# A change to a kernel

A Trainium2 kernel in raw Bass. Each change is traced through the code before it is run; then its result is given, and at the end why.

## The inputs

From the reference program:

~~~python
kernel_name = 'mk_perceiver_d4_seqx_r4_8d9d63'
~~~

The reference program's inputs, by name, type and shape:

~~~text
x: float32 [16, 64, 256]
ctx_1024: float32 [16, 1601, 256]
mask_Bx1x1xS2_fk0: float32 [16, 1, 1, 1601]
mask_BxS2_ik0: int32 [16, 1601]
L0_xattn_Wq: float32 [256, 256]
L0_xattn_bq: float32 [256]
L0_xattn_Wk: float32 [256, 256]
L0_xattn_bk: float32 [256]
L0_xattn_Wv: float32 [256, 256]
L0_xattn_bv: float32 [256]
L0_xattn_Wo: float32 [256, 256]
L0_xattn_bo: float32 [256]
L0_attn_qkv_w: float32 [768, 256]
L0_attn_proj_w: float32 [256, 256]
L0_attn_proj_b: float32 [256]
L0_attn_slopes: float32 [16]
L0_ffn_gate_w: float32 [64, 256]
L0_ffn_gate_bias: float32 [64]
L0_ffn_Wg: float32 [64, 176, 256]
L0_ffn_Wu: float32 [64, 176, 256]
L0_ffn_Wd: float32 [64, 256, 176]
L0_ffn_Sg: float32 [352, 256]
L0_ffn_Su: float32 [352, 256]
L0_ffn_Sd: float32 [256, 352]
L1_xattn_Wq: float32 [256, 256]
L1_xattn_bq: float32 [256]
L1_xattn_Wk: float32 [256, 256]
L1_xattn_bk: float32 [256]
L1_xattn_Wv: float32 [256, 256]
L1_xattn_bv: float32 [256]
L1_xattn_Wo: float32 [256, 256]
L1_xattn_bo: float32 [256]
L1_attn_Wq: float32 [256, 1024]
L1_attn_Wk: float32 [256, 1024]
L1_attn_Wv: float32 [256, 1024]
L1_attn_Wo: float32 [1024, 256]
L1_ffn_fast_b: float32 [16, 16]
L1_ffn_w_fc: float32 [1024, 256]
L1_ffn_w_proj: float32 [256, 1024]
L1_ffn_u: float32 [1024, 16]
L1_ffn_v: float32 [16, 256]
L1_ffn_gate: float32 []
L2_xattn_Wq: float32 [256, 256]
L2_xattn_bq: float32 [256]
L2_xattn_Wk: float32 [256, 256]
L2_xattn_bk: float32 [256]
L2_xattn_Wv: float32 [256, 256]
L2_xattn_bv: float32 [256]
L2_xattn_Wh: float32 [256, 256]
L2_xattn_bh: float32 [256]
L2_attn_lower_bound: float32 [256]
L2_attn_W_in: float32 [256, 768]
L2_attn_b_in: float32 [768]
L2_attn_W_out: float32 [256, 256]
L2_attn_b_out: float32 [256]
L2_attn_gamma: float32 [256]
L2_attn_beta: float32 [256]
L2_ffn_router_w: float32 [256, 14]
L2_ffn_w1: float32 [14, 256, 512]
L2_ffn_b1: float32 [14, 512]
L2_ffn_w2: float32 [14, 512, 256]
L2_ffn_b2: float32 [14, 256]
L3_xattn_Wq: float32 [256, 256]
L3_xattn_bq: float32 [256]
L3_xattn_Wk: float32 [256, 256]
L3_xattn_bk: float32 [256]
L3_xattn_Wv: float32 [256, 256]
L3_xattn_bv: float32 [256]
L3_xattn_Wo: float32 [256, 256]
L3_xattn_bo: float32 [256]
L3_attn_Wq: float32 [256, 256]
L3_attn_bq: float32 [256]
L3_attn_Wk: float32 [256, 256]
L3_attn_bk: float32 [256]
L3_attn_Wv: float32 [256, 256]
L3_attn_bv: float32 [256]
L3_ffn_W1: float32 [1024, 256]
L3_ffn_b1: float32 [1024]
L3_ffn_W2: float32 [256, 1024]
L3_ffn_b2: float32 [256]
L3_ffn_scale: float32 []
~~~

## The kernel

This version passes the check below. Parts that the changes do not touch are left out, as marked.

~~~python
from contextlib import ExitStack, contextmanager
import numpy as np
import concourse.bass as bass
from concourse import mybir
F32 = mybir.dt.float32
I32 = mybir.dt.int32
F32R = mybir.dt.float32r
ALU = mybir.AluOpType
ACT = mybir.ActivationFunctionType
AX = mybir.AxisListType
P = 128
B, S, D = 16, 64, 256
TOK = B * S
TILES = TOK // P
KC = D // P
HALF = 512
CTX = 1601
HEADS = 16
PAIRS = HEADS // 2
KEY_TILES = -(-CTX // P)
LAST_KEYS = CTX - (KEY_TILES - 1) * P
# ... lines 22 to 54 left out
    def bank(self, i):
        return self.ps[i // 2][:, (i % 2) * 512:(i % 2) * 512 + 512]
# ... lines 57 to 71 left out
def norm(net, tag, src, gamma=None, beta=None):
    nc, d = net.nc, net.dram
    with ExitStack() as mem, stage(nc, "chain stats_ready std_ready xn_ready turned taken cols") as (
# ... lines 75 to 100 left out
        def _(act):
# ... lines 102 to 105 left out
            for t in range(TILES):
                act.wait_ge(turned, t + 1)
                for c in range(KC):
                    kw = dict(scale=gb[:, c:c + 1], bias=gb[:, KC + c:KC + c + 1]) if gamma else {}
                    fn = ACT.Identity if gamma else ACT.Copy
# ... lines 111 to 121 left out
def project(net, tag, w, bias, chunks=KC, extra=None, src=None, w_sb=None, out=None):
# ... lines 123 to 158 left out
def query_stacks(net, tag, wq, bq, mask, q_rows, m_rows):
    nc, d = net.nc, net.dram
    with ExitStack() as mem, stage(nc, "w_in m_in full q_full q_high q_low m_full m_high m_low stored") as (
# ... lines 162 to 170 left out
            sp.dma_start(w[:], d[wq].rearrange("(c p) n -> p c n", p=P)).then_inc(w_in, 16)
            sp.dma_start(col[:], d[bq]).then_inc(w_in, 16)
            if mask:
                sp.dma_start(m[:].bitcast(I32) if mask == "mask_int" else m[:], d[mask]).then_inc(m_in, 16)
            stores = 0
            if mask:
                sp.wait_ge(m_high, 1)
                sp.wait_ge(m_low, 1)
                sp.dma_start(m_rows, m_parts[:].bitcast(F32)).then_inc(stored, 16)
                stores += 1
            for part in (0, 1, 2):
                sp.wait_ge(q_low if part == 2 else q_high, KC)
                for c in range(KC):
                    for j in range(4):
                        sp.dma_start(q_rows[32 * part:32 * part + 32, 4 * c + j, :],
                                     parts[32 * j:32 * j + 32, part // 2, c, :].bitcast(F32)).then_inc(stored, 16)
                        stores += 1
            sp.wait_ge(stored, 16 * stores)
        @block.tensor
        def _(pe):
            pe.wait_ge(w_in, 32)
            for c in range(KC):
                for h in range(2):
                    for k in range(KC):
                        last = nc.tensor.matmul(net.bank(2 * c + h), w[:, k, c * P:(c + 1) * P],
                                                net.xnT[:, k, h * HALF:(h + 1) * HALF], start=(k == 0), stop=(k == KC - 1))
                last.then_inc(full, 1)
        @block.vector
        def _(dve):
            if mask:
                dve.wait_ge(m_in, 16)
                if mask == "mask_f32":
                    nc.vector.tensor_scalar(m[:], m[:], -1e9, None, ALU.mult).then_inc(m_full, 1)
                else:
                    nc.vector.tensor_scalar(m[:], m[:].bitcast(I32), 0.0, -3e38, ALU.is_equal, ALU.mult).then_inc(m_full, 1)
                dve.wait_ge(m_high, 1)
                nc.vector.tensor_tensor(m_parts[:, 1], m[:], m_parts[:, 0], ALU.subtract).then_inc(m_low, 1)
            dve.wait_ge(w_in, 32)
            for c in range(KC):
                dve.wait_ge(full, c + 1)
                nc.vector.tensor_scalar(q[:, c], net.ps[c][:], col[:, c:c + 1], 0.25, ALU.add, ALU.mult).then_inc(q_full, 1)
            for c in range(KC):
                dve.wait_ge(q_high, c + 1)
                nc.vector.tensor_tensor(parts[:, 1, c], q[:, c], parts[:, 0, c], ALU.subtract).then_inc(q_low, 1)
        @block.scalar
        def _(act):
            if mask:
                act.wait_ge(m_full, 1)
                nc.scalar.activation(m_parts[:, 0], m[:], ACT.Copy).then_inc(m_high, 1)
            for c in range(KC):
                act.wait_ge(q_full, c + 1)
                nc.scalar.activation(parts[:, 0, c], q[:, c], ACT.Copy).then_inc(q_high, 1)
def cross_attention(net, tag, wk, bk, wv, bv, q_rows, m_rows):
    nc, d = net.nc, net.dram
    USES = 8 + 2 * PAIRS
    ROWS = 98 if m_rows is not None else 96
    STACKED = 16 * (12 + (m_rows is not None))
    SPLIT = 1024
    PART = [(0, SPLIT), (SPLIT, CTX)]
    EVEN = CTX + CTX % 2
    MID = SPLIT + (EVEN - SPLIT) // 4 * 2
    EDGE = HALF - (MID - SPLIT)
# ... lines 233 to 251 stand in the diff
        ctxT = net.sb(tag + "_ctx", [P, 2, KC, CTX], ctx=mem)
        kh = net.sb(tag + "_kh", [P, CTX], F32R, ctx=mem)
        kl = net.sb(tag + "_kl", [P, CTX], F32R, ctx=mem)
        stack = net.sb(tag + "_ks", [P, PAIRS, EVEN], F32R, ctx=mem)
        v = net.sb(tag + "_v", [P, 2, KEY_TILES, D], ctx=mem)
        prob = net.sb(tag + "_p", [P, RING, CTX], ctx=mem)
        probT = net.sb(tag + "_pT", [P, 2, KEY_TILES, P], ctx=mem)
        qs = net.sb(tag + "_qs", [P, 2, PAIRS, S], F32R, ctx=mem)
        qb = net.sb(tag + "_q", [P, 2, PAIRS, 2, S], F32R, ctx=mem)
        part_max = net.sb(tag + "_mx", [P, RING, 2], ctx=mem)
        negmax = net.sb(tag + "_nm", [P, RING], ctx=mem)
        sums = net.sb(tag + "_sum", [P, RING], ctx=mem)
# ... lines 264 to 273 stand in the diff
            if c:
                return base(b)
            return 0 if isinstance(b, int) and b == 0 else base(b) - 6
        def v_use(b):
            return base(b) + 6
        def score_use(b, hp):
            last = isinstance(b, int) and b == B - 1
            return base(b) + 2 * hp + (2 if hp < 2 else 6 if hp < 6 or last else 8)
        def batches(eng, one):
            with eng.Fori(0, B // 2 - 1) as i:
                one(i, 0, False)
                one(i, 1, False)
            one(B // 2 - 1, 0, False)
            one(B // 2 - 1, 1, True)
        def following(i, u):
            return (i, 1) if u == 0 else (i + 1, 0)
        @block.sync
        def _(sp):
            for n, w in enumerate((wk, wv)):
                sp.dma_start(wts[:, n], d[w].rearrange("(c p) n -> p c n", p=P)).then_inc(w_in, 16)
            sp.dma_start(col[:], d[bk]).then_inc(bias_in, 16)
            sp.dma_start(bvb[:], spread(d[bv], (P, D))).then_inc(bias_in, 16)
            def load_context(b, u):
                sp.dma_start(ctxT[:, u], d["ctxT"][bass.ds(b, 1)].rearrange("o c p n -> p (o c) n")).then_inc(ctx_in[u], 16)
            def load_queries(b, u):
                sp.dma_start(qs[0:96, u].bitcast(F32), q_rows[:, :, bass.ds(b * S, S)]).then_inc(q_in[u], 16)
            def stack_keys(b, c):
                sp.wait_ge(k_low, 4 * b + 2 * c + 2)
                for part, src in enumerate((kh, kl, kh)):
                    for j in range(4):
                        sp.dma_start(stack[32 * part:32 * part + 32, 4 * c + j, 0:CTX].bitcast(F32),
                                     src[32 * j:32 * j + 32, :].bitcast(F32)).then_inc(stack_in[c], 16)
                if m_rows is not None:
                    rows = m_rows[bass.ds(b, 1)].rearrange("o r n -> r o n")
                    sp.dma_start(stack[96:98, 4 * c:4 * c + 4, 0:CTX].bitcast(F32), spread(rows, (2, 4, CTX))).then_inc(stack_in[c], 16)
            def one(i, u, last):
                b = 2 * i + u
                if not isinstance(b, int):
                    sp.wait_ge(slot_full, v_use(b) + 4)
                    load_context(b + 2, u)
                    load_queries(b + 2, u)
                if not last:
                    stack_keys(b + 1, 0)
                    stack_keys(b + 1, 1)
            for b in range(2):
                load_context(b, b)
                load_queries(b, b)
            stack_keys(0, 0)
            stack_keys(0, 1)
            batches(sp, one)
        @block.tensor
        def _(pe):
            pe.wait_ge(w_in, 32)
            pe.wait_ge(ones_set, (EVEN > CTX) + (m_rows is not None))
            def start_use(use, h):
                pe.wait_ge(slot_free[h], use // 2 + 1)
                return slots[h]
            def project_k(i, u, c):
                b = 2 * i + u
                if c == 0:
                    pe.wait_ge(ctx_in[u], i * 16 + 16)
                for h, (lo, hi) in enumerate(PART):
                    slot = start_use(k_use(b, c), h)
                    for a in range(lo, hi, HALF):
                        z = min(a + HALF, hi)
                        for k in range(KC):
                            last = nc.tensor.matmul(slot[:, a - lo:z - lo], wts[:, 0, k, c * P:(c + 1) * P],
                                                    ctxT[:, u, k, a:z], start=(k == 0), stop=(k == KC - 1))
                    last.then_inc(slot_full, 1)
            def project_v(i, u):
                b = 2 * i + u
                for g, (lo, hi) in enumerate(GROUPS):
                    slot = start_use(v_use(b) + g // 2 * 2, g % 2)
                    for t in range(lo, hi):
                        n = P if t < KEY_TILES - 1 else LAST_KEYS
                        for k in range(KC):
                            last = nc.tensor.matmul(slot[0:n, (t - lo) * D:(t - lo + 1) * D],
                                                    ctxT[:, u, k, t * P:t * P + n], wts[:, 1, k, :],
                                                    start=(k == 0), stop=(k == KC - 1))
                    last.then_inc(slot_full, 1)
            def scores(i, u, hp):
                b = 2 * i + u
                if hp == 0:
                    pe.wait_ge(q_ready, b * 2 + 2)
                if hp in (0, 4):
                    pe.wait_ge(stack_in[hp // 4], STACKED * (b + 1))
                for h, (lo, hi) in enumerate(PART):
                    slot = start_use(score_use(b, hp), h)
                    for a, z, at in SCORE_BLOCKS[h]:
                        last = nc.tensor.matmul(slot[:, at:at + z - a], qb[0:ROWS, u, hp], stack[0:ROWS, hp, a:z],
                                                start=True, stop=True)
# ... lines 365 to 385 stand in the diff
                for t in range(KEY_TILES):
                    n = P if t < KEY_TILES - 1 else LAST_KEYS
                    last = nc.tensor.matmul(outs[u][32 * j:32 * j + 32, c * P:(c + 1) * P],
                                            v[0:n, u, t, hp * 32:(hp + 1) * 32], probT[0:n, hp % 2, t, :],
                                            start=(t == 0), stop=(t == KEY_TILES - 1))
                last.then_inc(pv_done, 1)
# ... lines 392 to 409 stand in the diff
            project_k(0, 0, 0)
            project_k(0, 0, 1)
            scores(0, 0, 0)
            scores(0, 0, 1)
            project_v(0, 0)
            batches(pe, one)
        @block.vector
        def _(dve):
            dve.sem_inc(slot_free0, 1)
# ... lines 419 to 424 stand in the diff
            dve.wait_ge(bias_in, 32)
            def take_q(i, u):
                b = 2 * i + u
                dve.wait_ge(q_in[u], i * 16 + 16)
                for e in range(2):
                    nc.vector.tensor_scalar(qb[0:96, u, :, e, :], qs[0:96, u], net.parity[0:96, 12 + e:13 + e], None,
                                            ALU.mult).then_inc(q_ready, 1)
            def low_k(i, u, c):
                b = 2 * i + u
                for h, (lo, hi) in enumerate(PART):
                    dve.wait_ge(k_high, 4 * b + 2 * c + h + 1)
                    nc.vector.scalar_tensor_tensor(kl[:, lo:hi], slots[h][:, 0:hi - lo], col[:, c:c + 1], kh[:, lo:hi],
                                                   ALU.add, ALU.subtract).then_inc(slot_free[h], 1)
                    dve.wait_ge(slot_free[h], k_use(b, c) // 2 + 2)
                    dve.sem_inc(k_low, 1)
            def take_v(i, u):
                b = 2 * i + u
                for g, (lo, hi) in enumerate(GROUPS):
                    n = P if g < 3 else LAST_KEYS
                    dve.wait_ge(slot_full, v_use(b) + g + 1)
                    nc.vector.tensor_tensor(
                        v[0:n, u, lo:hi, :], slots[g % 2][0:n, 0:(hi - lo) * D].rearrange("p (t f) -> p t f", f=D),
                        spread(bvb[0:n, :].unsqueeze(1), (n, hi - lo, D)), ALU.add).then_inc(slot_free[g % 2], 1)
            def take_scores(i, u, hp):
                b, s = 2 * i + u, hp % RING
                dve.wait_ge(turn_full, b * 4 * PAIRS + 4 * hp + 4)
                for h, (lo, hi) in enumerate(PART):
                    dve.wait_ge(slot_full, score_use(b, hp) + h + 1)
                    nc.vector.tensor_scalar(prob[:, s, lo:hi], slots[h][:, SCORE_AT[h]:SCORE_AT[h] + hi - lo], 0.0, None,
                                            ALU.add, ALU.max, accum_out=part_max[:, s, h:h + 1]).then_inc(slot_free[h], 1)
                for f in slot_free:
                    dve.wait_ge(f, score_use(b, hp) // 2 + 2)
                nc.vector.tensor_reduce(negmax[:, s:s + 1], part_max[:, s, :], AX.X, ALU.max,
                                        negate=True).then_inc(negmax_ready, 1)
            def take_turn(i, u, hp):
                b = 2 * i + u
                dve.wait_ge(pv_done, b * PAIRS + hp + 1)
                for g in (0, 1):
# ... lines 463 to 469 stand in the diff
            def take_output(i, u):
                b = 2 * i + u
                dve.wait_ge(pv_done, 2 + b * PAIRS + PAIRS)
                nc.vector.tensor_scalar(half_o[:], o_psum(u)[:, :, 0], net.parity[:, 12:13], None,
                                        ALU.mult).then_inc(o_taken, 1)
                dve.wait_ge(o_taken, 4 + 2 * b + 1)
                nc.vector.scalar_tensor_tensor(net.actT[:, 0:KC, bass.ds(b * S, S)], o_psum(u)[:, :, 1],
                                               net.parity[:, 13:14], half_o[:], ALU.mult, ALU.add).then_inc(o_taken, 1)
            def one(i, u, last):
                nxt = following(i, u)
# ... lines 480 to 502 stand in the diff
            if EVEN > CTX:
                nc.vector.tensor_scalar(stack[:, :, CTX:EVEN], net.ones[:, 0:PAIRS].unsqueeze(2), 0.0, None,
                                        ALU.mult).then_inc(ones_set, 1)
            if m_rows is not None:
                nc.vector.tensor_copy(qb[96:98].rearrange("p u h e s -> p (u h) (e s)"),
                                      spread(net.ones[96:98, :].unsqueeze(1), (2, 2 * PAIRS, P))).then_inc(ones_set, 1)
            take_q(0, 0)
            low_k(0, 0, 0)
            low_k(0, 0, 1)
# ... lines 512 to 517 stand in the diff
        def _(pool):
            with pool.Fori(0, B) as b:
                for hp in range(PAIRS):
                    s = hp % RING
                    pool.wait_ge(rsum_ready, b * PAIRS + hp + 1)
                    nc.gpsimd.tensor_tensor(prob[:, s, SPLIT:CTX], prob[:, s, SPLIT:CTX],
                                            spread(rsum[:, hp % 2:hp % 2 + 1], (P, CTX - SPLIT)), ALU.mult).then_inc(tail_ready, 1)
        @block.scalar
        def _(act):
            act.wait_ge(bias_in, 32)
            def high_k(i, u, c):
                b = 2 * i + u
                if c:
                    act.wait_ge(stack_in[0], STACKED * (b + 1))
                elif not (isinstance(b, int) and b == 0):
                    act.wait_ge(stack_in[1], STACKED * b)
                for h, (lo, hi) in enumerate(PART):
# ... lines 535 to 549 stand in the diff
                nc.scalar.activation(prob[:, s, :], prob[:, s, :], ACT.Exp, bias=negmax[:, s:s + 1],
                                     accum_out=sums[:, s:s + 1]).then_inc(exp_done, 1)
            def normalise(i, u, hp):
                act.wait_ge(rsum_ready, (2 * i + u) * PAIRS + hp + 1)
                nc.scalar.activation(prob[:, hp % RING, 0:SPLIT], prob[:, hp % RING, 0:SPLIT], ACT.Copy,
                                     scale=rsum[:, hp % 2:hp % 2 + 1]).then_inc(prob_ready, 1)
# ... lines 556 to 570 stand in the diff
            normalise(0, 0, 0)
            exps(0, 0, 1)
            batches(act, one)
def self_attention(net, tag, width, chunks, wts, extra_bias):
    with ExitStack() as mem:
        F = chunks * P
        qT = net.sb(tag + "_qT", [P, chunks, TOK], ctx=mem)
        kT = net.sb(tag + "_kT", [P, chunks, TOK], ctx=mem)
        rotary(net, tag, chunks, wts, (qT, kT))
        attend_batches(net, tag, width, chunks, wts[4], extra_bias, qT, kT)
def rotary(net, tag, chunks, wts, outs):
    nc, d = net.nc, net.dram
    UNITS = [(t, c, h) for t in range(2) for c in range(chunks) for h in range(2)]
    with ExitStack() as mem, stage(nc, "wq_in wk_in tab_in full taken rotated") as (
            block, wq_in, wk_in, tab_in, full, taken, rotated):
        w = net.sb(tag + "_w", [P, 4, KC, chunks * P], ctx=mem)
        tabs = net.sb(tag + "_rope", [P, 2, S], ctx=mem)
        part = net.sb(tag + "_part", [P, 2, 2, HALF], ctx=mem)
        @block.sync
        def _(sp):
            for n in range(4):
                sp.dma_start(w[:, n], d[wts[n]].rearrange("(c p) n -> p c n", p=P)).then_inc((wq_in, wk_in)[n // 2], 16)
            sp.dma_start(tabs[:], d[tag + "_rope"]).then_inc(tab_in, 16)
        @block.tensor
        def _(pe):
            for n, (t, c, h) in enumerate(UNITS):
                if c == h == 0:
                    pe.wait_ge((wq_in, wk_in)[t], 32)
                if n >= 4:
                    pe.wait_ge(taken, 2 * (n - 3))
                for r in range(2):
                    for k in range(KC):
                        last = nc.tensor.matmul(net.bank(2 * (n % 4) + r), w[:, 2 * t + r, k, c * P:(c + 1) * P],
                                                net.xnT[:, k, h * HALF:(h + 1) * HALF], start=(k == 0), stop=(k == KC - 1))
                last.then_inc(full, 1)
        @block.vector
        def _(dve):
            dve.wait_ge(tab_in, 16)
            for n, (t, c, h) in enumerate(UNITS):
                dve.wait_ge(full, n + 1)
                if n >= 2:
                    dve.wait_ge(rotated, n - 1)
                for r in range(2):
                    nc.vector.tensor_tensor(part[:, n % 2, r].rearrange("p (b s) -> p b s", s=S),
                                            net.bank(2 * (n % 4) + r).rearrange("p (b s) -> p b s", s=S),
                                            spread(tabs[:, r:r + 1], (P, B // 2, S)), ALU.mult).then_inc(taken, 1)
        @block.gpsimd
        def _(pool):
            for n, (t, c, h) in enumerate(UNITS):
                pool.wait_ge(taken, 2 * n + 2)
                nc.gpsimd.tensor_tensor(outs[t][:, c, h * HALF:(h + 1) * HALF], part[:, n % 2, 0], part[:, n % 2, 1],
                                        ALU.add).then_inc(rotated, 1)
def attend_batches(net, tag, width, chunks, wv, extra_bias, qT, kT):
    nc, d = net.nc, net.dram
    F = chunks * P
    N = chunks * S
    names = ("w_in tab_in xb_ready kb_ready q_ready s_full biased maxed soft p_ready turned pt_ready v_full v_ready "
             "o_full o_ready added inverted summed act_done zeroed bias_ready")
    with ExitStack() as mem, stage(nc, names) as (
            block, w_in, tab_in, xb_ready, kb_ready, q_ready, s_full, biased, maxed, soft, p_ready, turned, pt_ready,
            v_full, v_ready, o_full, o_ready, added, inverted, summed, act_done, zeroed, bias_ready):
        w = net.sb(tag + "_wv", [P, KC, F], ctx=mem)
# ... lines 633 to 678 left out
        def _(pe):
            def scores(b, u):
                pe.wait_ge(q_ready, 2 * b + 2)
# ... lines 682 to 732 left out
        def _(dve):
            for sem, count in ((act_done, 1), (pt_ready, 1), (v_ready, 1), (s_full, 2), (v_full, 2), (o_full, 2),
                               (turned, 2), (biased, 2), (o_ready, 2)):
                dve.sem_inc(sem, count)
# ... lines 737 to 783 left out
        def _(act):
            def queries(b, u):
                act.wait_ge(s_full, b + 1)
                for e in range(2):
                    at = 2 * (width // P) + e
                    nc.scalar.activation(qb[:, u, :, e, :], qT[:, :, bass.ds(b * S, S)], ACT.Copy,
                                         scale=net.parity[:, at:at + 1]).then_inc(q_ready, 1)
            def values(b, u):
                act.wait_ge(o_full, b + 1)
                act.wait_ge(v_full, b + 3)
                nc.scalar.activation(v2[:, u], v_ps[:, 0:F], ACT.Copy).then_inc(v_ready, 1)
            def exps(b, u):
                act.wait_ge(soft, b + 1)
                nc.scalar.activation(sc[:, u], sc[:, u], ACT.Exp).then_inc(p_ready, 1)
            def output(b):
                act.wait_ge(summed, b + 1)
                nc.scalar.activation(net.actT[:, 0:chunks, bass.ds(b * S, S)],
                                     a_ps.rearrange("p (c s) -> p c s", s=S), ACT.Copy).then_inc(act_done, 1)
            def step(b, u):
                if inside(b - 1):
                    output(b - 1)
                if inside(b + 1):
                    exps(b + 1, 1 - u)
# ... lines 807 to 811 left out
            exps(0, 0)
# ... lines 813 to 816 left out
def causal_attention(net, tag):
    nc, d = net.nc, net.dram
    names = "w_in xb_ready qk_full qk_ready v_full v_ready s_full chain p_ready turned pt_ready o_full added"
    with ExitStack() as mem, stage(nc, names) as (
# ... lines 821 to 871 left out
        def _(dve):
            dve.sem_inc(added, 1)
            dve.sem_inc(v_full, 1)
# ... lines 875 to 916 left out
def route_groups(net, tag, rwT):
    nc, d = net.nc, net.dram
    E, G, K = 64, 8, 8
    with ExitStack() as mem, stage(nc, "w_in logits sig chain rw_ready turned ones_set") as (
            block, w_in, logits, sig, chain, rw_ready, turned, ones_set):
# ... lines 922 to 957 left out
        def _(dve):
# ... lines 959 to 963 left out
            nc.vector.memset(rwT[:], 0.0).then_inc(ones_set, 1)
            dve.wait_ge(ones_set, 1)
            nc.vector.memset(rwT[E:E + 1, :], 1.0).then_inc(ones_set, 1)
# ... lines 967 to 994 left out
            for h in range(2):
                nc.vector.tensor_copy(rwT[0:E, h * HALF:(h + 1) * HALF], net.bank(1 + h)[0:E, :]).then_inc(ones_set, 1)
            dve.wait_ge(ones_set, 4)
# ... lines 998 to 1057 left out
def experts(net, tag, packed, tiles, rows, rwT, b2, gated):
# ... lines 1059 to 1067 left out
    with ExitStack() as mem, stage(nc, names) as (
# ... lines 1069 to 1104 left out
        def _(pe):
# ... lines 1106 to 1116 left out
            def one(i, first, last_pair):
                for n in range(UNITS):
# ... lines 1119 to 1122 left out
                    for j in range(KINDS):
# ... lines 1124 to 1127 left out
                        elif j == 0:
# ... lines 1129 to 1159 left out
        def _(dve):
            for sem in (act_done, up_done, h_ready, h_lo, down_done):
                dve.sem_inc(sem, 2)
# ... lines 1163 to 1197 left out
        def _(act):
            def split_high(tile, u, wait):
                act.wait_ge(w_in[u], wait)
                nc.scalar.activation(wh[:, u], w[:, u, 0:o_s + P], ACT.Copy).then_inc(w_hi, 1)
            def one(i, first, last_pair):
                for n in range(UNITS):
# ... lines 1204 to 1214 left out
                    nc.scalar.activation(hh[:, n % 2], h[:, n % 2], ACT.Copy).then_inc(h_hi, 1)
# ... lines 1216 to 1218 left out
            nc.scalar.activation(xh[:], net.xnT[:], ACT.Copy).then_inc(x_hi, 1)
            nc.scalar.activation(rh[:], rwT[:], ACT.Copy).then_inc(x_hi, 1)
# ... lines 1221 to 1223 left out
            for half in range(2):
                nc.scalar.activation(out_sb[:, 0, half * HALF:(half + 1) * HALF], acc[0][half], ACT.Copy).then_inc(out_ready, 1)
# ... lines 1226 to 1230 left out
def ternary(net, tag, name, tiles, cols, out):
    nc, d = net.nc, net.dram
    MAGIC = 12582912.0
    with ExitStack() as mem, stage(nc, "w_in chain ready turned taken") as (block, w_in, chain, ready, turned, taken):
# ... lines 1235 to 1274 left out
        def _(act):
            for c in range(cols // P):
                for h in range(0, tiles, 4):
# ... lines 1278 to 1280 left out
                    nc.scalar.activation(out[:, c, h * P:z * P], net.bank(n % 8)[:, 0:(z - h) * P], ACT.Copy).then_inc(taken, 1)
# ... lines 1282 to 1338 left out
def scan_mixer(net, tag, y):
    nc, d = net.nc, net.dram
    names = "w_in made taken chain pchain u_ready p_ready out_ready turned y_taken"
    with ExitStack() as mem, stage(nc, names) as (
# ... lines 1343 to 1381 left out
        def _(act):
# ... lines 1383 to 1388 left out
            for t in range(TILES):
                act.wait_ge(turned, t + 1)
                nc.scalar.activation(y[:, t, :], net.bank(t)[:, 0:D], ACT.Copy).then_inc(y_taken, 1)
# ... lines 1392 to 1427 left out
        def _(pool):
# ... lines 1429 to 1437 left out
            pool.sem_inc(p_ready, 1)
# ... lines 1439 to 1510 left out
                                        m4[:, i:i + 1], None, ALU.mult).then_inc(e_ready, 1)
            for h in range(2):
                dve.wait_ge(c_made, h + 1)
                tok = slice(h * HALF, (h + 1) * HALF)
                nc.vector.scalar_tensor_tensor(c1[:, tok], net.bank(2 + h)[0:R, :], scale[:, 0:1], own[:, tok], ALU.mult,
                                               ALU.mult).then_inc(c_taken, 1)
            for n in range(8):
                r, tok = n // 2, slice((n % 2) * HALF, (n % 2 + 1) * HALF)
                dve.wait_ge(g_made, n + 1)
                nc.vector.scalar_tensor_tensor(gm[:, r, tok], net.bank(n)[0:R, :], scale[:, 0:1], own[:, tok], ALU.mult,
                                               ALU.mult).then_inc(g_taken, 1)
def heads_reshaped(net, tag, scratch):
    nc, d = net.nc, net.dram
    names = "turned taken stored loaded turned_back taken_back"
    with ExitStack() as mem, stage(nc, names) as (block, turned, taken, stored, loaded, turned_back, taken_back):
        a = net.sb(tag + "_a", [P, TILES, D], ctx=mem)
        r = net.sb(tag + "_r", [P, TILES, D], ctx=mem)
        @block.sync
        def _(sp):
            for t in range(TILES):
                sp.wait_ge(taken, t + 1)
                for e in range(2):
                    sp.dma_start(scratch[2 * t + e].rearrange("h s f -> s h f"),
                                 a[e * S:(e + 1) * S, t, :].rearrange("p (h f) -> p h f", f=16)).then_inc(stored, 16)
            sp.wait_ge(stored, 32 * TILES)
            flat = scratch.rearrange("b h s f -> (b h s f)").rearrange("(t p n) -> p t n", p=P, n=D)
            sp.dma_start(r[:], flat).then_inc(loaded, 16)
        @block.tensor
        def _(pe):
            for t in range(TILES):
                for c in range(KC):
                    last = nc.tensor.transpose(net.bank(t)[:, c * P:(c + 1) * P], net.actT[:, c, t * P:(t + 1) * P],
                                               net.ident[:])
                last.then_inc(turned, 1)
            pe.wait_ge(loaded, 16)
            pe.wait_ge(taken, TILES)
            for t in range(TILES):
                for c in range(KC):
                    last = nc.tensor.transpose(net.bank(t)[:, c * P:(c + 1) * P], r[:, t, c * P:(c + 1) * P], net.ident[:])
                last.then_inc(turned_back, 1)
        @block.scalar
        def _(act):
            for t in range(TILES):
                act.wait_ge(turned, t + 1)
                nc.scalar.activation(a[:, t, :], net.bank(t)[:, 0:D], ACT.Copy).then_inc(taken, 1)
            for t in range(TILES):
                act.wait_ge(turned_back, t + 1)
                nc.scalar.activation(net.actT[:, 0:KC, t * P:(t + 1) * P],
                                     net.bank(t)[:, 0:D].rearrange("p (c n) -> p c n", c=KC), ACT.Copy).then_inc(taken_back, 1)
def program(nc, dram, out, only=None):
    with ExitStack() as ctx:
        net = Net(nc, dram, ctx)
        scratch = nc.dram_tensor("heads_scratch", (B, HEADS, S, 16), F32, kind="Internal").ap()
        q_rows = nc.dram_tensor("query_rows", (96, PAIRS, TOK), F32, kind="Internal").ap()
        m_rows = nc.dram_tensor("mask_rows", (B, 2, CTX), F32, kind="Internal").ap()
        load_all(net)
        def xattn(layer, wo, bo, mask=None, scratch=None):
            pre = f"L{layer}_xattn_"
            norm(net, f"nx{layer}", net.x)
            query_stacks(net, f"q{layer}", pre + "Wq", pre + "bq", mask, q_rows, m_rows)
            cross_attention(net, f"x{layer}", pre + "Wk", pre + "bk", pre + "Wv", pre + "bv", q_rows,
                            m_rows if mask else None)
            if scratch is not None:
                heads_reshaped(net, f"xr{layer}", scratch)
            project(net, f"px{layer}", pre + wo, pre + bo)
        xattn(0, "Wo", "bo")
        norm(net, "na0", net.x)
        self_attention(net, "a0", 32, 2, ["L0_q", "L0_qr", "L0_k", "L0_kr", "L0_v"], "alibi")
        project(net, "pa0", "L0_proj", "L0_proj_b")
        norm(net, "nf0", net.x)
        with ExitStack() as mem:
            rwT = net.sb("rw0", [P, TOK], ctx=mem)
            route_groups(net, "r0", rwT)
            experts(net, "e0", "L0_pack", L0_TILES, P, rwT, "L0_b2", True)
        xattn(1, "Wo", "bo", "mask_f32")
        norm(net, "na1", net.x)
        with net.eight_chunks("act_a1"):
            self_attention(net, "a1", 128, 8, ["L1_q", "L1_qr", "L1_k", "L1_kr", "L1_v"], "band")
            project(net, "pa1", "L1_attn_Wo", None, chunks=8)
        norm(net, "nf1", net.x)
        with net.eight_chunks("act_f1"), ExitStack() as mem:
            wfcT = net.sb("wfcT", [P, KC, 1024], ctx=mem)
            wprT = net.sb("wprT", [P, 8, D], ctx=mem)
            ternary(net, "tf", "L1_ffn_w_fc", 8, 256, wfcT)
            ternary(net, "tp", "L1_ffn_w_proj", 2, 1024, wprT)
            bit_hidden(net, "bh", wfcT)
            project(net, "pf1", None, None, chunks=8, w_sb=wprT)
        xattn(2, "Wh", "bh", scratch=scratch)
        norm(net, "na2", net.x)
        with net.eight_chunks("act_mix"), ExitStack() as mem:
            y = net.sb("mix_y", [P, TILES, D], ctx=mem)
            scan_mixer(net, "sm", y)
            norm(net, "ny2", y, "L2_attn_gamma", "L2_attn_beta")
        project(net, "pa2", "L2_attn_W_out", "L2_attn_b_out", src=net.xnT)
        norm(net, "nf2", net.x)
        with ExitStack() as mem:
            rwT = net.sb("rw2", [P, TOK], ctx=mem)
            route_top1(net, "r2", rwT)
            experts(net, "e2", "L2_pack", L2_TILES, P, rwT, "L2_ffn_b2", False)
        xattn(3, "Wo", "bo", "mask_int")
        norm(net, "na3", net.x)
        causal_attention(net, "a3")
        norm(net, "nf3", net.x)
        with net.eight_chunks("act_f3"), ExitStack() as mem:
            gm = net.sb("gm", [64, 4, TOK], ctx=mem)
            e2 = net.sb("e2f", [64, 4, D], ctx=mem)
            lora_hidden(net, "lh", gm, e2)
            project(net, "pf3", "L3_ffn_W2T", "L3_ffn_b2", chunks=8, out=out,
                    extra=lambda t: [(gm[:, r, t * P:(t + 1) * P], e2[:, r, :]) for r in range(4)])
L0_ROWS = 64 * 176 + 352
L0_TILES = 2 * -(-L0_ROWS // (2 * P))
L2_TILES = 14 * 4
def _columns(v, chunks):
    return np.ascontiguousarray(v.reshape(chunks, P).T)
def _rope(head_dim, sections):
    inv = (1.0 / 10000.0 ** (np.arange(0, head_dim, 2, dtype=np.float32) / np.float32(head_dim))).astype(np.float32)
    ang = np.arange(S, dtype=np.float32)[:, None] * inv[None, :]
    j = np.arange(P) % head_dim
    f = ang.T[j % (head_dim // 2)]
    sign = np.where(j < head_dim // 2, -1.0, 1.0).astype(np.float32)[:, None]
    return np.stack([np.cos(f), np.sin(f) * sign], 1).astype(np.float32)
def _rotated(w, head_dim):
    shape = w.shape
    w = w.reshape(shape[0], -1, 2, head_dim // 2)
    return np.ascontiguousarray(w[:, :, ::-1, :].reshape(shape))
def arrange(a):
    f = np.float32
    o = {"x": np.ascontiguousarray(a["x"].reshape(TOK, D))}
    T = lambda m: np.ascontiguousarray(m.T)
    row = lambda v: np.ascontiguousarray(v.reshape(1, -1))
    o["ctxT"] = np.ascontiguousarray(a["ctx_1024"].transpose(0, 2, 1).reshape(B, KC, P, CTX))
    o["mask_f32"] = np.ascontiguousarray(a["mask_Bx1x1xS2_fk0"].reshape(B, CTX))
# ... lines 1643 to 1734 left out
~~~

## The check

Each version is built for the chip and then run in the instruction-level simulator with its race detector on. The run must end, and the outputs must be finite and agree with the reference within bounds. A version can fail by a data race, a semaphore race, a deadlock, NaN or inf, wrong values, a read of memory that it has not written, or a refusal by the build. The simulator fills memory that was never written with NaN and refuses most reads of bytes that still belong to an earlier tile. The race detector takes semaphore waits and drains, with what follows from them, as order. Queue order serves between TensorE's matmuls and transposes, except in the row-tile case below; on another engine it does not order a compute instruction's write after an earlier compute instruction's read, whatever the distance. It also counts as data races, when nothing orders them, two engines on one PSUM bank and 32-partition quadrant, reads included; two matmuls from different row tiles of one tiling mode into one bank and quadrant; and two Pool instructions in which different Q7 cores both read or both write the same 16 partitions, the cores being counted from each operand's start partition. A wait on an engine's compute instruction covers its earlier compute instructions. Most reads of SBUF or PSUM bytes last written under another tensor's name are refused, padding included.

## Change 1, to the kernel above

~~~diff
--- before.py
+++ after.py
@@ -233,19 +233,20 @@
     SCORE_BLOCKS = [[(0, HALF, 0), (HALF, SPLIT, HALF)], [(SPLIT, MID, EDGE), (MID, EVEN, HALF)]]
     SCORE_AT = (0, EDGE)
     GROUPS = [(0, 4), (4, 8), (8, 12), (12, 13)]
-    EARLY_INVERSE = (0,)
-    EARLY_EXPS = (3,)
+    INVERSE_LATE = (3, 5, 7)
+    INVERSE_AHEAD = (3, 5, 7)
+    K_AT = (3, 5)
     RING = 4
     names = ("w_in bias_in ctx_in0 ctx_in1 q_in0 q_in1 stack_in0 stack_in1 slot_full slot_free0 slot_free1 turn_full "
-             "turn_free0 turn_free1 ones_set q_ready negmax_ready exp_done rsum_ready prob_ready pv_done k_high k_low "
+             "turn_free0 turn_free1 turn_free2 ones_set q_ready negmax_ready exp_done rsum_ready prob_ready pv_done k_high k_low "
              "o_taken tail_ready")
     with ExitStack() as mem, stage(nc, names) as (
             block, w_in, bias_in, ctx_in0, ctx_in1, q_in0, q_in1, stack_in0, stack_in1, slot_full, slot_free0,
-            slot_free1, turn_full, turn_free0, turn_free1, ones_set, q_ready, negmax_ready, exp_done, rsum_ready,
+            slot_free1, turn_full, turn_free0, turn_free1, turn_free2, ones_set, q_ready, negmax_ready, exp_done, rsum_ready,
             prob_ready, pv_done, k_high, k_low, o_taken, tail_ready):
         ctx_in, q_in, stack_in = (ctx_in0, ctx_in1), (q_in0, q_in1), (stack_in0, stack_in1)
         slot_free = (slot_free0, slot_free1)
-        turn_free = (turn_free0, turn_free1)
+        turn_free = (turn_free0, turn_free1, turn_free2)
         wts = net.sb(tag + "_w", [P, 2, KC, D], ctx=mem)
         col = net.sb(tag + "_bk", [P, KC], ctx=mem)
         bvb = net.sb(tag + "_bv", [P, D], ctx=mem)
@@ -264,10 +265,10 @@
         rsum = net.sb(tag + "_rs", [P, 2], ctx=mem)
         half_o = net.sb(tag + "_o", [P, KC, S], ctx=mem)
         slots = net.ps[0:2]
-        turns = (net.bank(4), net.bank(5))
-        outs = (net.bank(6), net.bank(7))
+        turns = (net.bank(4), net.bank(5), net.bank(6))
+        outs = [net.bank(7)[:, u * 2 * P:(u + 1) * 2 * P] for u in range(2)]
         def o_psum(u):
-            return outs[u][:, 0:2 * P].rearrange("p (c e s) -> p c e s", c=KC, e=2)
+            return outs[u].rearrange("p (c e s) -> p c e s", c=KC, e=2)
         def base(b):
             return 2 + USES * b
         def k_use(b, c):
@@ -365,21 +366,21 @@
                     last.then_inc(slot_full, 1)
             def turn(i, u, hp, groups):
                 b = 2 * i + u
-                pe.wait_ge(tail_ready if groups[0] else prob_ready, b * PAIRS + hp + 1)
                 for g in groups:
                     lo, hi = GROUPS[g]
-                    pe.wait_ge(turn_free[g % 2], b * 2 * PAIRS + 2 * hp + g // 2 + 1)
+                    pe.wait_ge(prob_ready if g < 2 else tail_ready, b * PAIRS + hp + 1)
+                    pe.wait_ge(turn_free[g % 3], (b * PAIRS + hp) * (1 + (g % 3 == 0)) + g // 3 + 1)
                     for t in range(lo, hi):
                         n = P if t < KEY_TILES - 1 else LAST_KEYS
-                        last = nc.tensor.transpose(turns[g % 2][0:n, (t - lo) * P:(t - lo + 1) * P],
+                        last = nc.tensor.transpose(turns[g % 3][0:n, (t - lo) * P:(t - lo + 1) * P],
                                                    prob[:, hp % RING, t * P:t * P + n], net.ident[:])
                     last.then_inc(turn_full, 1)
             def attend(i, u, hp):
                 b, c, j = 2 * i + u, hp // 4, hp % 4
                 if hp == 0:
-                    pe.wait_ge(o_taken, 2 * b + 2)
-                for f in turn_free:
-                    pe.wait_ge(f, b * 2 * PAIRS + 2 * hp + 3)
+                    pe.wait_ge(o_taken, 2 * b + 4)
+                for f, per_pair in zip(turn_free, (2, 1, 1)):
+                    pe.wait_ge(f, (b * PAIRS + hp + 1) * per_pair + 1)
                 if hp == 0:
                     for f in slot_free:
                         pe.wait_ge(f, v_use(b) // 2 + 3)
@@ -392,18 +393,16 @@
             def one(i, u, last):
                 nxt = following(i, u)
                 for n in range(PAIRS):
-                    turn(i, u, n, (0, 1))
+                    turn(i, u, n, (0, 1, 2))
                     if n < 6:
                         scores(i, u, n + 2)
                     elif not last:
-                        if n == 6:
-                            project_k(*nxt, 1)
                         scores(*nxt, n - 6)
-                    if n == 3 and not last:
-                        project_k(*nxt, 0)
-                    turn(i, u, n, (2, 3))
+                    turn(i, u, n, (3,))
                     if n:
                         attend(i, u, n - 1)
+                    if n in K_AT and not last:
+                        project_k(*nxt, K_AT.index(n))
                 if not last:
                     project_v(*nxt)
                 attend(i, u, PAIRS - 1)
@@ -419,6 +418,7 @@
             dve.sem_inc(slot_free1, 1)
             dve.sem_inc(turn_free0, 1)
             dve.sem_inc(turn_free1, 1)
+            dve.sem_inc(turn_free2, 1)
             dve.sem_inc(turn_full, 4 * RING)
             dve.sem_inc(pv_done, 2)
             dve.sem_inc(o_taken, 4)
@@ -463,7 +463,7 @@
                     lo, hi = GROUPS[g]
                     dve.wait_ge(turn_full, 4 * RING + b * 4 * PAIRS + 4 * hp + g + 1)
                     nc.vector.tensor_copy(probT[:, hp % 2, lo:hi, :].rearrange("p t n -> p (t n)"),
-                                          turns[g % 2][:, 0:(hi - lo) * P]).then_inc(turn_free[g % 2], 1)
+                                          turns[g % 3][:, 0:(hi - lo) * P]).then_inc(turn_free[g % 3], 1)
             def invert_sum(i, u, hp):
                 dve.wait_ge(exp_done, (2 * i + u) * PAIRS + hp + 1)
                 nc.vector.reciprocal(rsum[:, hp % 2:hp % 2 + 1], sums[:, hp % RING:hp % RING + 1]).then_inc(rsum_ready, 1)
@@ -480,23 +480,20 @@
                 for n in range(PAIRS):
                     if n == 5 and not last:
                         take_q(*nxt)
-                    early = n in EARLY_INVERSE
-                    if not early:
-                        take_turn(i, u, n)
-                    if n < 7:
-                        invert_sum(i, u, n + 1)
-                    elif not last:
-                        invert_sum(*nxt, 0)
-                    if early:
-                        take_turn(i, u, n)
-                    if n < 6:
-                        take_scores(i, u, n + 2)
-                    elif not last:
-                        if n == 6:
-                            low_k(*nxt, 1)
-                        take_scores(*nxt, n - 6)
-                    if n == 3 and not last:
-                        low_k(*nxt, 0)
+                    take_turn(i, u, n)
+                    inverse = (n - 1) % PAIRS not in INVERSE_AHEAD and (n < 7 or not last)
+                    if inverse and n not in INVERSE_LATE:
+                        invert_sum(*((i, u, n + 1) if n < 7 else (*nxt, 0)))
+                    if n < 6 or not last:
+                        coming = (i, u, n + 2) if n < 6 else (*nxt, n - 6)
+                        take_scores(*coming)
+                    if inverse and n in INVERSE_LATE:
+                        invert_sum(*((i, u, n + 1) if n < 7 else (*nxt, 0)))
+                    if n < 6 or not last:
+                        if n in INVERSE_AHEAD:
+                            invert_sum(*coming)
+                    if n in K_AT and not last:
+                        low_k(*nxt, K_AT.index(n))
                 if not last:
                     take_v(*nxt)
                 take_output(i, u)
@@ -512,6 +509,8 @@
             take_scores(0, 0, 0)
             take_scores(0, 0, 1)
             invert_sum(0, 0, 0)
+            if 7 in INVERSE_AHEAD:
+                invert_sum(0, 0, 1)
             take_v(0, 0)
             batches(dve, one)
         @block.gpsimd
@@ -535,15 +534,14 @@
                     act.wait_ge(slot_full, k_use(b, c) + h + 1)
                     nc.scalar.activation(kh[:, lo:hi], slots[h][:, 0:hi - lo], ACT.Identity,
                                          bias=col[:, c:c + 1]).then_inc(k_high, 1)
-            def take_turn(i, u, hp):
+            def take_turn(i, u, hp, g):
                 b = 2 * i + u
                 act.wait_ge(pv_done, b * PAIRS + hp + 1)
-                for g in (2, 3):
-                    lo, hi = GROUPS[g]
-                    n = P if g < 3 else LAST_KEYS
-                    act.wait_ge(turn_full, 4 * RING + b * 4 * PAIRS + 4 * hp + g + 1)
-                    nc.scalar.activation(probT[0:n, hp % 2, lo:hi, :].rearrange("p t n -> p (t n)"),
-                                         turns[g % 2][0:n, 0:(hi - lo) * P], ACT.Copy).then_inc(turn_free[g % 2], 1)
+                lo, hi = GROUPS[g]
+                n = P if g < 3 else LAST_KEYS
+                act.wait_ge(turn_full, 4 * RING + b * 4 * PAIRS + 4 * hp + g + 1)
+                nc.scalar.activation(probT[0:n, hp % 2, lo:hi, :].rearrange("p t n -> p (t n)"),
+                                     turns[g % 3][0:n, 0:(hi - lo) * P], ACT.Copy).then_inc(turn_free[g % 3], 1)
             def exps(i, u, hp):
                 s = hp % RING
                 act.wait_ge(negmax_ready, (2 * i + u) * PAIRS + hp + 1)
@@ -556,15 +554,14 @@
             def one(i, u, last):
                 nxt = following(i, u)
                 for n in range(PAIRS):
+                    take_turn(i, u, n, 2)
                     if n < 7 or not last:
                         normalise(*((i, u, n + 1) if n < 7 else (*nxt, 0)))
-                    if n in EARLY_EXPS:
-                        exps(i, u, n + 2)
-                    if n in (3, 6) and not last:
-                        high_k(*nxt, n // 6)
-                    take_turn(i, u, n)
-                    if n not in EARLY_EXPS and (n < 6 or not last):
+                    take_turn(i, u, n, 3)
+                    if n < 6 or not last:
                         exps(*((i, u, n + 2) if n < 6 else (*nxt, n - 6)))
+                    if n in K_AT and not last:
+                        high_k(*nxt, K_AT.index(n))
             high_k(0, 0, 0)
             high_k(0, 0, 1)
             exps(0, 0, 0)
~~~

### Trace

**Step 1. Hunks in order.**
- Constants: EARLY_* give way to INVERSE_LATE, INVERSE_AHEAD and K_AT. A semaphore `turn_free2` joins `names`, the unpacking and the `turn_free` tuple.
- PSUM: `turns` becomes banks 4, 5, 6; both `outs` become 256-column halves of bank 7.
- TensorE `turn`: the ready wait is chosen per group, the bank is g % 3, and the `turn_free` counts are new. `attend`: `o_taken` waits for 2b+4, with new `turn_free` totals.
- TensorE `one`: groups 0 to 2 before the scores, group 3 after; `project_k` after n = 3 and n = 5.
- VectorE: `turn_free2` seeded with 1, `take_turn` banks, `one` reordered, one extra inverse in the prelude.
- ScalarE: `take_turn` takes one g; `one` reordered; `high_k` at n = 3 and 5.

**Step 2. Names and seeds.** Both `names` and the `as (...)` tuple place turn_free2 after turn_free1 and before ones_set, so the unpacking stays aligned. The seed is `dve.sem_inc(turn_free2, 1)`. No printed use of EARLY_INVERSE or EARLY_EXPS survives.

**Step 3. turn_free counts.** Let p = 8b+hp. Per pair, bank 4 is freed by VectorE (g = 0) and ScalarE (g = 3); bank 5 by VectorE (g = 1); bank 6 by ScalarE (g = 2).
- p = 0: g0 waits 0·2+0+1 = 1, the seed. g1 waits 1, g2 waits 1. g3 waits 0·2+1+1 = 2, seed plus VectorE's g0 copy.
- p = 1: g0 waits 3 (seed, g0, g3), g1 waits 2, g2 waits 2, g3 waits 4.
- p = 127: g0 waits 255, g3 waits 256, g1 and g2 wait 128.

Can ScalarE's increment stand in for VectorE's on turn_free0? ScalarE's g3 copy needs g3's transpose, which waited for VectorE's g0 copy. The increments therefore arrive in one order only. For `attend`, (p+1)·2+1 and (p+1)+1 are the full totals after pair p.

**Step 4. turn_full.** TensorE increments in group order 0, 1, 2, 3, and both readers wait for 16+4p+g+1. ScalarE's g = 2 reads bank 6 with n = 128, and g = 3 reads bank 4 with n = 65, the rows the transpose wrote. DVE and ACT on bank 4 are separated by TensorE's wait for the g0 copy, so no two engines meet on one bank.

**Step 5. Does the ready wait cover the columns?** Groups 0 and 1 are keys 0 to 1023, scaled by `normalise` into `prob[..., 0:SPLIT]`, signalled by prob_ready. Groups 2 and 3 are keys 1024 to 1600, scaled by GpSimd and signalled by tail_ready. `prob_ready if g < 2 else tail_ready` matches.

**Step 6. The shared bank 7.** Can `take_output(b)` read it while TensorE writes batch b+1's half? `attend(b+1, 0)` waits o_taken >= 2(b+1)+4 = 2b+6. The count is 4 seeded plus 2 per batch, so batch b's second instruction gives exactly 4+2(b+1) = 2b+6. Both reads are finished. For b = 0 the wait is 4, the seed. In the other direction, `take_output(b)` waits pv_done >= 2+8b+8, after `attend(b, 7)`, and no write of bank 7 is left in that batch.

Can start=True in one half harm the other? The Trainium skill's PSUM page states that the first matmul clears bits, not data, over the bank and the written quadrants. Each group's 13 matmuls finish in issue order before the next group starts, so no partial sum is open. Row tiles all start at partition 0, and 65 and 128 rows both need the full row height. All 4 quadrants and both 128-column halves are written before the read.

**Step 7. Slot order.** base(0) = 2, so the uses are: k 0 and 2, scores 4 and 6, v 8 and 10, scores hp 2..5 at 12..18, next k(0) at 20, hp 6 and 7 at 22 and 24, next k(1) at 26, next scores at 28 and 30. TensorE's new order: n = 3 issues hp 5 (18) then project_k 0 (20); n = 4 gives 22; n = 5 gives 24 then project_k 1 (26); n = 6 gives 28. VectorE's `take_scores` and `low_k` follow the same order, and ScalarE's `high_k` calls sit at the same n. In the last batch no k is projected, and score_use gives 20 and 22 relative to 12, as `last` says.

Does the earlier k(1) let the DMA overwrite `stack` rows 4 to 7 under a reader? `stack_keys(b+1, 1)` waits k_low, behind k_high, behind slot_full of use 26, which TensorE issues after scores hp 7. Rows 0 to 3 follow likewise after hp 5. `kh` is protected by ScalarE's stack_in waits.

**Step 8. Order of the inverses.** n = 0: (−1) % 8 = 7 is ahead, so none. n = 1: inverse 2. n = 2: inverse 3. n = 3: take_scores(5), 4, then 5. n = 4: none. n = 5: 6, then 7. n = 6: none. n = 7: next 0, next 1. The prelude supplies 0 and 1. The sequence is unbroken, so rsum_ready keeps its meaning; in the last batch n = 7 does none and 2 to 7 are all done.

**Step 9. rsum overwritten early?** Inverse 5 at n = 3 writes `rsum[1]`, which `normalise` 3 and GpSimd's tail 3 read. Before it, `take_scores(5)` waits slot_full of scores(5); TensorE issues those after `turn(i, u, n, (0, 1, 2))`, whose g2 waited tail_ready of pair 3 and whose g0 waited prob_ready. Both readers are done. The same holds for 7 at n = 5 and next 1 at n = 7. Of the others, 4 at n = 3 needs tail 2, covered by turn_full of pair 3's g0, which follows turn(2). Inverse 2 at n = 1 and 3 at n = 2 close the same way. `sums` slots recur after four pairs, and ScalarE waits for rsum_ready in between.

**Step 10. A cycle?** At n = 3, VectorE's inverse 5 waits exp_done of pair 5. ScalarE reaches it after take_turn(3, 2), normalise 4 (inverse 4 precedes on VectorE), take_turn(3, 3) and exps 5. TensorE's g3 needs only VectorE's earlier g0 copy and tail 3. No link points past inverse 5. At n = 7 the same chain ends before project_v, which needs only slots freed by take_scores(next 1) and then by take_v. ScalarE's high_k at n = 5 waits stack_in[0], a DMA released by low_k at n = 3. `attend(b+1, 0)` waits for take_output(b), and VectorE gets there needing only `attend(b, 7)`, earlier on TensorE. In the prelude, inverse 1 waits for exps 1, after normalise 0, after inverse 0.

**Step 11. probT reuse.** ScalarE's two calls each wait pv_done >= p+1; with 2 seeded, that is attend p−2, the last reader of the same half. `attend(p)` waits for all four copies.

**Step 12. Weighing.** No fault was found in banks, counts, order or indices. The riskiest new access is the inverse written two pairs ahead into `rsum`, closed by g2's tail_ready wait before the scores; the next is bank 7, closed by `pe.wait_ge(o_taken, 2 * b + 4)`. The forecast is a pass; what remains is a hidden dependency in lines left out.

Verdict before the run: it passes the check (chance of passing: 91 in 100).

### Result

The version passed the check.

## Why change 1 passed

A near version deadlocked:

~~~text
DeadlockException: Deadlock detected!
simulate(): machine quiescent with 40 timeline(s) still parked — deadlock:
  core 0 I-2646: parked on SemWait { wait: SyncWait { sync_type: semaphore, id: 122, ant_name: Some("k_high_337"), wait_mode: sem_ge_reg, wait_value: None, wait_reg: Some("DVE_tmp_2643") }, receive_overhead_ns: 7 }
  core 0 I-3511: parked on SemWait { wait: SyncWait { sync_type: semaphore, id: 119, ant_name: Some("rsum_ready_334"), wait_mode: sem_ge_reg, wait_value: None, wait_reg: Some("Pool_tmp_3508") }, receive_overhead_ns: 35 }
[cut]
~~~

From that version to this one:

~~~diff
--- before.py
+++ after.py
@@ -234,7 +234,7 @@
     SCORE_AT = (0, EDGE)
     GROUPS = [(0, 4), (4, 8), (8, 12), (12, 13)]
-    INVERSE_LATE = (3, 7)
+    INVERSE_LATE = (3, 5, 7)
     INVERSE_AHEAD = (3, 5, 7)
-    K_AT = (2, 5)
+    K_AT = (3, 5)
     RING = 4
     names = ("w_in bias_in ctx_in0 ctx_in1 q_in0 q_in1 stack_in0 stack_in1 slot_full slot_free0 slot_free1 turn_full "
@@ -1572,5 +1572,4 @@
             project(net, f"px{layer}", pre + wo, pre + bo)
         xattn(0, "Wo", "bo")
-        return
         norm(net, "na0", net.x)
         self_attention(net, "a0", 32, 2, ["L0_q", "L0_qr", "L0_k", "L0_kr", "L0_v"], "alibi")
~~~

The fragile place is where the K projections sit in the slot rotation. `k_use` and `score_use` hard-code it: in batch 0, pair 5's scores are use 18, the next batch's first K projection use 20, pair 6's scores 22, pair 7's 24, the second K projection 26 and the next scores 28. `start_use` makes TensorE wait for `use // 2 + 1`, so its issue order must follow these numbers. `K_AT = (3, 5)` does: n = 3 issues pair 5, then use 20; n = 5 issues pair 7, then use 26.

The near version's `K_AT = (2, 5)` puts use 20 after pair 4's scores (use 16). Uses 0 to 16 plus the seed bring each `slot_free` to 10, while `project_k` waits for 11. The eleventh increment belongs to pair 5's scores, which TensorE issues only afterwards, so it waits on itself in the first trip.

The message fits. I-2646, whose register is a DVE one, waits for `k_high`: likely `low_k` at n = 2, starved because `high_k` gets no projection. I-3511 on Pool waits for `rsum_ready`, likely for pair 4, whose inverse comes at n = 3. The rule comes from the code's own counts. Adding 5 to `INVERSE_LATE` only moves inverse 6 behind `take_scores`, and removing `return` only lets later layers run; neither explains these waits.

On a chip. No chip run of this version is shown, and a pass in the simulator leaves that open.

The trace in hindsight. Step 7 decided it: it numbered the uses and matched them to the issue order, which is what the near version broke. Step 10 is false where it says VectorE reaches `take_output` "needing only `attend(b, 7)`": outside the last batch `take_v(*nxt)` comes first and waits for `project_v`'s `slot_full`. That too is issued earlier on TensorE, so no cycle follows. The other counts recompute correctly, including `turn_free` at 255, 256 and 128 and `o_taken` at 2b+6. The pass settles, for the simulator, the doubt left about a hidden dependency in left-out lines.

To carry over. When a change moves a projection within a queue whose slot waits use hard-coded use numbers, list the numbers in the new issue order: where each use waits for the release of every lower one of its slot, as `use // 2 + 1` does, a use issued before a lower-numbered one of that slot on the same queue waits for itself.
